# A change to a kernel

A Trainium2 kernel in raw Bass. Each change is traced through the code before it is run; then its result is given, and at the end why.

## The inputs

From the reference program:

~~~python
kernel_name = 'mk_gps_d1_gnn_r8_1a441d'
~~~

The reference program's inputs, by name, type and shape:

~~~text
x: float32 [6250, 256]
src: int32 [100000]
dst: int32 [100000]
L0_gnn_weight: float32 [256, 256]
L0_gnn_attn_l: float32 [4, 64]
L0_gnn_attn_r: float32 [4, 64]
L0_mix_w_qkv: float32 [1536, 256]
L0_mix_w_out: float32 [256, 512]
L0_mix_b_out: float32 [256]
L0_ffn_router_w1: float32 [256, 128]
L0_ffn_router_b1: float32 [128]
L0_ffn_router_w2: float32 [128, 6]
L0_ffn_router_b2: float32 [6]
L0_ffn_expert_w1: float32 [6, 256, 256]
L0_ffn_expert_b1: float32 [6, 256]
L0_ffn_expert_w2: float32 [6, 256, 256]
L0_ffn_expert_b2: float32 [6, 256]
L0_ffn_expert_w3: float32 [6, 256, 256]
L0_ffn_expert_b3: float32 [6, 256]
~~~

## The kernel

This version passes the check below. Parts that the changes do not touch are left out, as marked.

~~~python
import concourse.bass as bass
from concourse import mybir
from contextlib import ExitStack
FP32 = mybir.dt.float32
FP32R = mybir.dt.float32r
I32 = mybir.dt.int32
ALU = mybir.AluOpType
ACT = mybir.ActivationFunctionType
AX = mybir.AxisListType
N, D = 6250, 256
GH, GC = 4, 64
MH, MC = 8, 64
MI = MH * MC
E, F, RH = 6, 256, 128
EPS = 1e-5
P = 125
T = N // P
KC = D // 128
CH = 5
CHUNKS = T // CH
XB = 4
PR = T // 2
KB, VB, LAG = 4, 3, 3
XTW = D + GH
GW = D + 2 * GH
SQ = MC + 1
Q = 10
SIZES = (4, 5, 5, 4, 4, 3)
ENDS = tuple(sum(SIZES[:g + 1]) for g in range(len(SIZES)))
GROUPS = len(SIZES)
RB = 4
SLOTS = 5
S = 128
HB = 2
REG = N + S
EP = 8
NT = (N + E * (S - 1)) // S
PAIRS = NT // HB
U = 7
U1 = 5
EL = 3
ROW = D + 6
C_NMR, C_R, C_W, C_TOK, C_POS = D, D + 1, D + 2, D + 4, D + 5
ROW1 = D + ROW
SKIP = 1 << 20
LW = KC * F
EW = 3 * LW
ROUNDS = 3 * E
AL_STEPS, R_STEPS = 6, 20
ROUTE_STEPS = (0, 1, 9, 14)
ROUTE = {end - 1: g for g, end in enumerate(ENDS)}
STATS_AT = {c: max(0, -(-(CH * c - 7) // 2)) for c in range(2, CHUNKS)}
PREP_EPS, PREP_BO, PREP_W = 1, 15, 20
POOL_C = 14
def group_of(i):
    return next(g for g in range(GROUPS) if i < ENDS[g])
def tiles_of(g):
    return range(2 * (ENDS[g] - SIZES[g]), 2 * ENDS[g])
def gps_layer(nc, x, src, dst, w_kv, w_q, w_oT, b_out, w_g, a_l, a_r, rw1, rb1, rw2, rb2,
              ew1, eb1, ew2, eb2, ew3, eb3, out):
    ctx = ExitStack()
    with ctx:
        def sb(name, shape, dt=FP32):
            return ctx.enter_context(nc.sbuf_tensor(name, shape, dt))
        def sem(name):
            return ctx.enter_context(nc.semaphore(name))
        def placed(name, shape, dt=FP32):
            at = -(-nc.sbuf_base // 32) * 32
            return sb(name, shape, dt), at
        def over(name, shape, at, dt=FP32):
            return nc.alloc_sbuf_tensor_at(name, shape, dt, offset=at)[:, :]
        xt_tab = nc.dram_tensor("xt_tab", (N, XTW), FP32, kind="Internal").ap()
        al_tab = nc.dram_tensor("al_tab", (N, GH), FP32, kind="Internal").ap()
        tab0 = nc.dram_tensor("tab0", (E * REG + S, ROW), FP32, kind="Internal").ap()
        tab1 = nc.dram_tensor("tab1", (E * REG + S, ROW1), FP32, kind="Internal").ap()
        wt_h = nc.dram_tensor("wt_h", (E, 128, EW), FP32, kind="Internal").ap()
        wt_l = nc.dram_tensor("wt_l", (E, 128, EW), FP32, kind="Internal").ap()
# ... lines 78 to 93 left out
        skip_rows = sb("skip_rows", [128, ROW1])
# ... lines 95 to 97 left out
        work = sb("work", [128, 6 * MI])
# ... lines 99 to 156 left out
        NTT = NT
        NM = -(-N // S)
# ... lines 159 to 170 left out
        tab_row = sb("tab_row", [1, 2, NTT], I32)
        tab_e = sb("tab_e", [1, 2, NTT], I32)
        fill = sb("fill", [1, 2, EP], I32)
        rb = [(arena, weight_in)[u >= U1][:, at:at + HB * ROW1].rearrange("p (b n) -> p b n", b=HB)
              for u in range(U) for at in (u % U1 * HB * ROW1,)]
        WT = HB * KC * S
        xe = staged[:, 0:2 * HB * D].rearrange("p (a b n) -> p a b n", a=2, b=HB)
        def halves(rows, at):
            return rows[:, at:at + WT].rearrange("p (b c n) -> p b c n", b=HB, c=KC)
        def rows_of(rows, at):
            return rows[:, at:at + HB * F].rearrange("p (b n) -> p b n", b=HB)
        hs1, hs2 = rows_of(work, 0), rows_of(work, HB * F)
        b3w = [rows_of(work, HB * F * (2 + b)) for b in range(2)]
        b3_sb = xring[:, 0:E * D]
# ... lines 185 to 187 left out
        in_h, h1_h, h2_h = [halves(now_h, WT * i) for i in range(3)]
        in_l, h1_l, h2_l = [halves(now_l, WT * i) for i in range(3)]
        be = [over(f"be{q}", [128, E * F], at) for q, at in enumerate((wkv_h_at, wkv_l_at))]
        kv_ps = [ctx.enter_context(nc.psum_tensor(f"kv_ps{b}", [128, 2 * MI], FP32)) for b in range(2)]
        pt = [ctx.enter_context(nc.psum_tensor(f"pt{b}", [128, 512], FP32)) for b in range(2)]
        xt_ps = ctx.enter_context(nc.psum_tensor("xt_ps", [128, 512], FP32))
        d_ps = ctx.enter_context(nc.psum_tensor("d_ps", [128, 512], FP32))
        def quad(bank):
            return bank[:, 0:WT].rearrange("p (b c n) -> p b c n", b=HB, c=KC)
        def two_rows(bank):
            return bank[:, 0:HB * F].rearrange("p (b n) -> p b n", b=HB)
# ... lines 199 to 204 left out
        tin_ps, th1_ps, th2_ps = quad(pt[0]), quad(pt[1]), quad(xt_ps)
        l1_ps, l2_ps = two_rows(banks[0]), two_rows(banks[1])
        l3_ps = [two_rows(banks[2 + b]) for b in range(2)]
# ... lines 208 to 236 left out
        cnt_done, tstep, tab_done, fill_out = sem("cnt_done"), sem("tstep"), sem("tab_done"), [sem(f"fill_out{k}") for k in range(2)]
        fill_ready = sem("fill_ready")
        r_in = [sem(f"r_in{u}") for u in range(U)]
        xe_done, tin_done, in_h_done, in_l_done = sem("xe_done"), sem("tin_done"), sem("in_h_done"), sem("in_l_done")
        l1_done, hs1_done, th1_done = sem("l1_done"), sem("hs1_done"), sem("th1_done")
        h1_h_done, h1_l_done = sem("h1_h_done"), sem("h1_l_done")
        l2_done, hs2_done, th2_done = sem("l2_done"), sem("hs2_done"), sem("th2_done")
        h2_h_done, h2_l_done = sem("h2_h_done"), sem("h2_l_done")
        l3_done, y_done, b3w_ready, b3w_done = sem("l3_done"), sem("y_done"), sem("b3w_ready"), sem("b3w_done")
        z_out = [sem(f"z_out{u}") for u in range(U)]
# ... lines 247 to 250 left out
        STORE = 16 * 3
        WIDE = (slice(0, 112), slice(112, P))
        def loaded(c):
            return x_in[c % XB], 32 * (c // XB + 1)
        def cv_tile(r):
            return 2 + 5 * r // 2
        def scattered(g):
            return 16 * sum(2 * SIZES[a] for a in range(g % RB, g + 1, RB))
        def experts(engine, regs, k, j):
            part = regs[(j // EL) % 2]
            engine.load(part, tab_e[0:1, k, j * HB:(j + EL) * HB])
            return [engine.snap(reg, min_val=0, max_val=E - 1) for reg in part]
        def expert_regs(engine, name):
            return [[engine.alloc_register(f"{name}{h}_{i}") for i in range(EL * HB)] for h in range(2)]
        def tiles(engine, k, regs, step):
            es = {}
            for j in range(-1, PAIRS + 2):
                if has(j) and j % EL == 0:
                    for i, e in enumerate(experts(engine, regs, k, j)):
                        es[j + i // HB, i % HB] = e
                step(j, es)
        def turn(n):
            return n // U
        def uses(u, n):
            return (n - u + U - 1) // U
        def has(j):
            return 0 <= j < PAIRS
        block = ctx.enter_context(nc.Block())
        @block.sync
        def _(sp):
            def chunks(w):
                return w.rearrange("(c p) n -> p c n", p=128)
            def wide(to, frm, signal):
                for part in WIDE:
                    sp.dma_start(to[part], frm[part]).then_inc(signal, 16)
            def put(r):
                e, at = r // 3, (r % 3) * LW
                for tab, half in ((wt_h, cv_h[r % 2].bitcast(FP32)), (wt_l, cv_l[r % 2])):
                    sp.dma_start(tab[e, :, at:at + LW], half).then_inc(cv_out[r % 2], 16)
            def take(r):
                sp.dma_start(cv_raw[r % 2].rearrange("p (c n) -> p c n", c=KC),
                             (ew1, ew2, ew3)[r % 3][r // 3].rearrange("(c p) n -> p c n", p=128)).then_inc(raw_in[r % 2], 16)
            def load_x(c):
                wide(xc[c % XB], x_t[:, c * CH:(c + 1) * CH, :], x_in[c % XB])
# ... lines 295 to 331 left out
            def load_x2(i):
                wide(x2in[:, i % SLOTS, :, :], x_t[:, 2 * i:2 * i + 2, :], x2_in[i % SLOTS])
# ... lines 334 to 337 left out
            for layer, b in enumerate((eb1, eb2)):
                sp.dma_start(be[layer], b.rearrange("e n -> (e n)").partition_broadcast(128)).then_inc(be_in, 16)
            for b in range(2):
                sp.wait_ge(cv_out[b], 16 * ROUNDS)
            for i in range(PR):
# ... lines 343 to 345 left out
                if i % 3 == 2 and i // 3 < E:
                    e = i // 3
                    sp.wait_ge(ma_done, i + 1)
                    for new, tab in ((we_h, wt_h), (we_l, wt_l)):
                        sp.dma_start(new[:, e * EW:(e + 1) * EW].bitcast(FP32), tab[e]).then_inc(we_in, 16)
            sp.wait_ge(y2_done, PR)
            sp.dma_start(b3_sb, eb3.rearrange("e n -> (e n)").partition_broadcast(128)).then_inc(b3_in, 16)
            sp.wait_ge(pool_c, POOL_C)
            for k in range(2):
                tab = (tab0, tab1)[k]
                sp.dma_start(tab[E * REG:E * REG + S, :], skip_rows[:, ROW1 - tab.shape[1]:ROW1]).then_inc(fill_out[k], 16)
            sp.wait_ge(fill_ready, 1)
            end_regs = [sp.alloc_register(f"end{e}") for e in range(E)]
            def fill_up(k):
                tab = (tab0, tab1)[k]
                rows = skip_rows[:, ROW1 - tab.shape[1]:ROW1]
                sp.load(end_regs, fill[0:1, k, 0:E])
                for reg in end_regs:
                    end = sp.snap(reg, min_val=0, max_val=(E - 1) * REG + N)
                    sp.dma_start(tab[bass.ds(end, S), :], rows).then_inc(fill_out[k], 16)
            fill_up(0)
            sp.wait_ge(tab_done, 1)
            sp.wait_ge(fill_out[0], 16 * (E + 1))
            for g in range(GROUPS - RB, GROUPS):
                sp.wait_ge(sc_out[g % RB], scattered(g))
            def load(k, j):
                tab = (tab0, tab1)[k]
                n = k * PAIRS + j
                for h in range(HB):
                    first = sp.value_load(tab_row[0:1, k, j * HB + h:j * HB + h + 1], min_val=0, max_val=E * REG)
                    if h == 0 and turn(n) > 0:
                        sp.wait_ge(z_out[n % U], turn(n) * 16 * HB)
                    sp.dma_start(rb[n % U][:, h, ROW1 - tab.shape[1]:ROW1], tab[bass.ds(first, S), :]).then_inc(r_in[n % U], 16)
            for k in range(2):
                if k == 1:
                    sp.wait_ge(tab_done, 2)
                    for u in range(U):
                        sp.wait_ge(z_out[u], 16 * HB * uses(u, PAIRS))
                    sp.wait_ge(fill_out[1], 16 * (E + 1))
                for j in range(PAIRS):
                    load(k, j)
                    if k == 0 and j == U - 1:
                        fill_up(1)
            for u in range(U):
                sp.wait_ge(z_out[u], 16 * HB * uses(u, 2 * PAIRS))
        @block.gpsimd
        def _(pool):
# ... lines 393 to 396 left out
            for old in (x_h, x_l):
                pool.memset(old[:, :, :, P:128].bitcast(FP32), 0.0).then_inc(pool_c, 1)
            def normal(t):
                c = t // CH
                if t % CH == 0:
                    pool.wait_ge(fin_done, 2 * c + 2)
                if t >= 4:
                    pool.wait_ge(pt_ready, t - 3)
                at = c % 2 * CH + t % CH
                pool.tensor_scalar(xn[:, t % 4, :], xc[c % XB][:, t % CH, :], rs[:, at:at + 1], nmr[:, at:at + 1],
                                   ALU.mult, ALU.add).then_inc(xn_ready, 1)
            def kv_lower(part):
                half, c = part // 2, part % 2
                cols = slice(half * MI, half * MI + MI)
                pool.wait_ge(kv_hd, half + 1)
                pool.tensor_tensor(wkv_l[:, c, cols], kv_raw[:, c, cols], wkv_h[:, c, cols].bitcast(FP32),
                                   ALU.subtract).then_inc(kv_ld, 1)
            for t in range(T):
                normal(t)
# ... lines 416 to 444 left out
            pool.iota(jj[:, :], pattern=[[1, NTT]], base=0, channel_multiplier=0,
                      allow_small_or_imprecise_dtypes=True).then_inc(pool_c, 1)
            pool.memset(skip_rows[:, 0:D + C_TOK], 0.0).then_inc(pool_c, 1)
            pool.iota(skip_rows[:, D + C_TOK:ROW1].bitcast(I32), pattern=[[0, 2]], base=SKIP,
                      channel_multiplier=0).then_inc(pool_c, 1)
            for g in range(GROUPS):
                pool.wait_ge(row_ready, g + 1)
                for j in range(2 * SIZES[g]):
                    pool.indirect_dma_start(out=tab0, out_offset=bass.IndirectOffsetOnAxis(ap=pos0[:, g % RB, j:j + 1], axis=0),
                                            in_=xr[g % RB][:, j, :], in_offset=None).then_inc(sc_out[g % RB], 16)
            for k in range(2):
                def third_bias(j):
                    n = k * PAIRS + j
                    for h in range(HB):
                        row = rb[n % U][:, h, :]
                        pool.wait_ge(b3w_ready, n * HB + h + 1)
                        pool.tensor_tensor(row[:, 0:D], b3w[n % 2][:, h, :], row[:, D:2 * D] if k == 0 else row[:, 0:D],
                                           ALU.add).then_inc(b3w_done, 1)
                def scatter(j):
                    u = (k * PAIRS + j) % U
                    for h in range(HB):
                        pool.wait_ge(y_done, (k * PAIRS + j) * HB + h + 1)
                        if k == 0:
                            pool.indirect_dma_start(
                                out=tab1, out_offset=bass.IndirectOffsetOnAxis(
                                    ap=rb[u][:, h, D + C_POS:D + C_POS + 1].bitcast(I32), axis=0),
                                in_=rb[u][:, h, :], in_offset=None, bounds_check=E * REG - 1, oob_is_err=False
                            ).then_inc(z_out[u], 16)
                        else:
                            pool.indirect_dma_start(
                                out=out, out_offset=bass.IndirectOffsetOnAxis(
                                    ap=rb[u][:, h, D + C_TOK:D + C_TOK + 1].bitcast(I32), axis=0),
                                in_=rb[u][:, h, 0:D], in_offset=None, bounds_check=N - 1, oob_is_err=False
                            ).then_inc(z_out[u], 16)
                for j in range(PAIRS + 2):
                    if has(j):
                        third_bias(j)
                    if has(j - 2):
                        scatter(j - 2)
        @block.scalar
        def _(act):
            def stdev(c):
                part = slice(c % 2 * CH, c % 2 * CH + CH)
                act.wait_ge(ag_done, (c + 1) * CH)
                act.activation(sd[:, part], mv[:, part, 1], ACT.Sqrt, bias=eps_sb[0:P, 0:1]).then_inc(sd_done, 1)
            def upper(i):
                act.wait_ge(pt_ready, 2 * i + 2)
                act.activation(x_h[:, 2 * i:2 * i + 2, :, 0:P], quad(pt[i % 2])[:, :, :, 0:P], ACT.Copy).then_inc(xh_ready, 1)
            def table(t):
                act.wait_ge(xt_ready, t + 1)
                if t % CH == 0 and t >= 2 * CH:
                    act.wait_ge(xt_out[t // CH % 2], STORE * (t // CH // 2))
                act.activation(xts[:, t % (2 * CH), :], banks[t % 4][0:P, 0:GW], ACT.Copy).then_inc(xts_done, 1)
            act.wait_ge(prep, PREP_EPS)
            stdev(0)
            act.wait_ge(wg_c, 1)
            act.activation(wg_h[:, :, :], wg_raw, ACT.Copy).then_inc(wg_hd, 1)
            upper(0)
            stdev(1)
# ... lines 504 to 521 left out
            def exps():
                act.activation(al[:, 2, :, :], al[:, 1, :, :], ACT.Exp).then_inc(ex_done, 1)
# ... lines 524 to 553 left out
            def step(i):
                if 0 <= i - 2 < PR:
                    act.wait_ge(rh_done, i - 1)
                    act.activation(rhT[:, :], rh_ps[:, 0:2 * P], ACT.Relu, bias=rb1_sb[:, 0:1]).then_inc(rhT_done, 1)
                if i < PR:
                    part = slice(i % 2 * 2, i % 2 * 2 + 2)
                    act.wait_ge(ag2_done, 2 * i + 2)
                    act.activation(sd[:, part], mv[:, part, 1], ACT.Sqrt, bias=eps_sb[0:P, 0:1]).then_inc(sd2_done, 1)
                if 0 <= i - 1 < PR:
                    g, q = group_of(i - 1), (i - 1) % 2
                    act.wait_ge(fin2_done, 2 * i)
                    if i >= 3:
                        act.wait_ge(t2_done, i - 2)
                    for h in range(2):
                        row = xr[g % RB][:, 2 * (i - 1) + h - tiles_of(g)[0], :]
                        act.activation(xnr[:, q, h, :], row[:, 0:D], ACT.Identity, bias=row[:, C_NMR:C_NMR + 1],
                                       scale=row[:, C_R:C_R + 1]).then_inc(xn2_done, 1)
                    act.wait_ge(t2_done, i)
                    act.activation(xTr[:, :, :, 0:P], quad(pt[q])[:, :, :, 0:P], ACT.Copy).then_inc(xT2_done, 1)
                if i - 2 in ROUTE:
                    b = ROUTE[i - 2]
                    n = 2 * SIZES[b]
                    act.wait_ge(lgx_ready, b + 1)
                    act.activation(lg[:, 2, 0:n, :], lg[:, 1, 0:n, :], ACT.Exp).then_inc(ex2_done, 1)
                if i - 4 in ROUTE:
                    b = ROUTE[i - 4]
                    n = 2 * SIZES[b]
                    act.wait_ge(d_ready, b + 1)
                    act.activation(tw[:, 5, 0:n], tw[:, 4, 0:n], ACT.Exp).then_inc(ex3_done, 1)
            for i in range(PR + 6):
                step(i)
            act.wait_ge(tab_done, 2)
            act_e = expert_regs(act, "act_e")
            act.wait_ge(b3_in, 16)
            for k in range(2):
                def normal(j):
                    n = k * PAIRS + j
                    act.wait_ge(r_in[n % U], 16 * HB * (turn(n) + 1))
                    for h in range(HB):
                        row = rb[n % U][:, h, :]
                        act.activation(xe[:, j % 2, h, :], row[:, D:2 * D], ACT.Identity,
                                       bias=row[:, D + C_NMR:D + C_NMR + 1],
                                       scale=row[:, D + C_R:D + C_R + 1]).then_inc(xe_done, 1)
                def third_bias(j, es):
                    n = k * PAIRS + j
                    if n >= 2:
                        act.wait_ge(b3w_done, (n - 1) * HB)
                    for h in range(HB):
                        w = D + C_W + k
                        act.activation(b3w[n % 2][:, h, :], b3_sb[:, bass.ds(es[j, h] * D, D)], ACT.Copy,
                                       scale=rb[n % U][:, h, w:w + 1]).then_inc(b3w_ready, 1)
                def step(j, es):
                    done = k * PAIRS + j + 1
                    if has(j + 1):
                        act.wait_ge(tin_done, done + 1)
                        act.activation(in_h, tin_ps, ACT.Copy).then_inc(in_h_done, 1)
                    if has(j + 2):
                        normal(j + 2)
                    if has(j):
                        act.wait_ge(th1_done, done)
                        act.activation(h1_h, th1_ps, ACT.Relu).then_inc(h1_h_done, 1)
                    if has(j - 1):
                        act.wait_ge(th2_done, done - 1)
                        act.activation(h2_h, th2_ps, ACT.Relu).then_inc(h2_h_done, 1)
                    if has(j):
                        third_bias(j, es)
                normal(0)
                tiles(act, k, act_e, step)
        @block.vector
        def _(dve):
            done = [0]
            def link(ins):
                done[0] += 1
                ins.then_inc(prep, 1)
                dve.wait_ge(prep, done[0])
            def bc(ap, n):
                return ap.unsqueeze(len(ap.shape)).to_broadcast([*ap.shape, n])
            def stats(tt):
# ... lines 632 to 643 left out
            def finish(c):
# ... lines 645 to 649 left out
                dve.wait_ge(fin_done, 2 * c + 1)
                dve.scalar_tensor_tensor(nmr[:, part], mv[:, part, 0], -1.0, rs[:, part], ALU.mult, ALU.mult).then_inc(fin_done, 1)
            def lower(i):
                dve.wait_ge(xh_ready, i + 1)
# ... lines 654 to 747 left out
            def lower_cv(r):
                dve.wait_ge(cvh_done, r + 1)
                dve.tensor_tensor(cv_l[r % 2], cv_raw[r % 2], cv_h[r % 2].bitcast(FP32), ALU.subtract).then_inc(cvl_done, 1)
# ... lines 751 to 884 left out
            tlink(dve.tensor_tensor(cnt[:, :, :], ends_ps, ebase[0:1, :, :], ALU.subtract))
            dve.tensor_copy(fill[:, :, :], ends_ps).then_inc(fill_ready, 1)
            ce = cnt[:, :, :].rearrange("p k e -> p (k e)")
            nc_v = ncmp.rearrange("p k e m -> p (k e) m")
# ... lines 889 to 893 left out
            for k in range(2):
# ... lines 895 to 904 left out
                tlink(dve.tensor_copy(tab_row[:, k, :], tf[:, 6, k, :]))
                dve.tensor_copy(tab_e[:, k, :], tf[:, 7, k, :]).then_inc(tab_done, 1)
            dve.wait_ge(tab_done, 2)
            dve_e = expert_regs(dve, "dve_e")
            dve.wait_ge(be_in, 32)
            for k in range(2):
                def plus_bias(rows, outp, layer, j, es, finished):
                    for h in range(HB):
                        dve.tensor_tensor(rows[:, h, :], outp[:, h, :], be[layer][:, bass.ds(es[j, h] * F, F)], ALU.add).then_inc(finished, 1)
                def plus_rows(j):
                    n = k * PAIRS + j
                    dve.wait_ge(l3_done, n + 1)
                    dve.wait_ge(b3w_done, (n + 1) * HB)
                    for h in range(HB):
                        row, w = rb[n % U][:, h, :], D + C_W + k
                        dve.scalar_tensor_tensor(row[:, 0:D], l3_ps[n % 2][:, h, :], row[:, w:w + 1], row[:, 0:D],
                                                 ALU.mult, ALU.add).then_inc(y_done, 1)
                def step(j, es):
                    done = k * PAIRS + j + 1
                    if has(j):
                        dve.wait_ge(l1_done, done)
                        plus_bias(hs1, l1_ps, 0, j, es, hs1_done)
                    if has(j + 1):
                        dve.wait_ge(in_h_done, done + 1)
                        dve.tensor_tensor(in_l, tin_ps, in_h.bitcast(FP32), ALU.subtract).then_inc(in_l_done, 1)
                    if has(j - 1):
                        dve.wait_ge(l2_done, done - 1)
                        plus_bias(hs2, l2_ps, 1, j - 1, es, hs2_done)
                    if has(j):
                        dve.wait_ge(h1_h_done, done)
                        dve.scalar_tensor_tensor(h1_l, th1_ps, 0.0, h1_h.bitcast(FP32), ALU.max, ALU.subtract).then_inc(h1_l_done, 1)
                    if has(j - 2):
                        plus_rows(j - 2)
                    if has(j - 1):
                        dve.wait_ge(h2_h_done, done - 1)
                        dve.scalar_tensor_tensor(h2_l, th2_ps, 0.0, h2_h.bitcast(FP32), ALU.max, ALU.subtract).then_inc(h2_l_done, 1)
                tiles(dve, k, dve_e, step)
        @block.tensor
        def _(pe):
            pe.wait_ge(pool_c, 4)
            def turn_in(i):
                for h in range(2):
# ... lines 947 to 951 left out
                    last.then_inc(pt_ready, 1)
            def product(outp, t, w_h, w_l):
                for c in range(KC):
                    pe.matmul(outp, x_h[:, t, c, :], w_h(c), start=c == 0, stop=False)
# ... lines 956 to 1069 left out
            pe.wait_ge(we_in, 32 * E)
            pe.wait_ge(tab_done, 2)
            pe_e = expert_regs(pe, "pe_e")
            def turned(outp, rows):
                for h in range(HB):
                    for c in range(KC):
                        last = pe.transpose(outp[:, h, c, :], rows[:, h, c * 128:(c + 1) * 128], ident[:, :])
                return last
            def expert_layer(outp, layer, hi, lo, e):
                at = e * EW + layer * LW
                for c in range(KC):
                    w = bass.ds(at + c * F, F)
                    pe.matmul(outp, hi[:, c, :], we_h[:, w], start=c == 0, stop=False)
                    pe.matmul(outp, hi[:, c, :], we_l[:, w], start=False, stop=False)
                    last = pe.matmul(outp, lo[:, c, :], we_h[:, w], start=False, stop=c == KC - 1)
                return last
            for k in range(2):
                def step(j, es):
                    done = k * PAIRS + j + 1
                    if has(j):
                        pe.wait_ge(in_l_done, done)
                        for h in range(HB):
                            last = expert_layer(l1_ps[:, h, :], 0, in_h[:, h, :, :], in_l[:, h, :, :], es[j, h])
                        last.then_inc(l1_done, 1)
                    if has(j + 1):
                        pe.wait_ge(xe_done, (done + 1) * HB)
                        turned(tin_ps, xe[:, (j + 1) % 2, :, :]).then_inc(tin_done, 1)
                    if has(j - 1):
                        pe.wait_ge(h1_l_done, done - 1)
                        for h in range(HB):
                            last = expert_layer(l2_ps[:, h, :], 1, h1_h[:, h, :, :], h1_l[:, h, :, :], es[j - 1, h])
                        last.then_inc(l2_done, 1)
                    if has(j):
                        pe.wait_ge(hs1_done, done * HB)
                        turned(th1_ps, hs1).then_inc(th1_done, 1)
                    if has(j - 2):
                        n = done - 3
                        pe.wait_ge(h2_l_done, n + 1)
                        if n >= 2:
                            pe.wait_ge(y_done, (n - 1) * HB)
                        for h in range(HB):
                            last = expert_layer(l3_ps[n % 2][:, h, :], 2, h2_h[:, h, :, :], h2_l[:, h, :, :], es[j - 2, h])
                        last.then_inc(l3_done, 1)
                    if has(j - 1):
                        pe.wait_ge(hs2_done, (done - 1) * HB)
                        turned(th2_ps, hs2).then_inc(th2_done, 1)
                tiles(pe, k, pe_e, step)
def kernel(**inputs):
    import numpy as np
    import concourse.bacc as bacc
    from concourse.bass_utils import run_bass_kernel_spmd as run
    wqkv = np.asarray(inputs["L0_mix_w_qkv"])
    given = {
        "x": inputs["x"], "src": inputs["src"], "dst": inputs["dst"],
        "w_kv": wqkv[MI:].T, "w_q": wqkv[:MI], "w_oT": np.asarray(inputs["L0_mix_w_out"]).T,
        "b_out": inputs["L0_mix_b_out"], "w_g": inputs["L0_gnn_weight"],
        "a_l": inputs["L0_gnn_attn_l"], "a_r": inputs["L0_gnn_attn_r"],
        "rw1": inputs["L0_ffn_router_w1"], "rb1": inputs["L0_ffn_router_b1"],
        "rw2": inputs["L0_ffn_router_w2"], "rb2": inputs["L0_ffn_router_b2"],
        "ew1": inputs["L0_ffn_expert_w1"], "eb1": inputs["L0_ffn_expert_b1"],
        "ew2": inputs["L0_ffn_expert_w2"], "eb2": inputs["L0_ffn_expert_b2"],
        "ew3": inputs["L0_ffn_expert_w3"], "eb3": inputs["L0_ffn_expert_b3"],
    }
    nc = bacc.Bacc("TRN2", target_bir_lowering=False, num_devices=1)
    arrays, aps = {}, []
    for name, a in given.items():
        a = np.ascontiguousarray(a)
        arrays[f"in_{name}"] = a
        aps.append(nc.dram_tensor(f"in_{name}", a.shape, mybir.dt.from_np(a.dtype), kind="ExternalInput").ap())
    out = nc.dram_tensor("out_x", (N, D), FP32, kind="ExternalOutput").ap()
    gps_layer(nc, *aps, out)
    r = run(nc, [arrays], core_ids=[0])
    return r.results[0]["out_x"]
~~~

## The check

Each version is built for the chip and then run in the instruction-level simulator with its race detector on. The run must end, and the outputs must be finite and agree with the reference within bounds. A version can fail by a data race, a semaphore race, a deadlock, NaN or inf, wrong values, a read of memory that it has not written, or a refusal by the build. The simulator fills memory that was never written with NaN and refuses most reads of bytes that still belong to an earlier tile.

## Change 1, to the kernel above

~~~diff
--- before.py
+++ after.py
@@ -42,6 +42,9 @@
 ROW = D + 6
 C_NMR, C_R, C_W, C_TOK, C_POS = D, D + 1, D + 2, D + 4, D + 5
 ROW1 = D + ROW
+ALL = 2 * PAIRS
+AHEAD = 5
+YB = 4
 SKIP = 1 << 20
 LW = KC * F
 EW = 3 * LW
@@ -72,7 +75,8 @@
         xt_tab = nc.dram_tensor("xt_tab", (N, XTW), FP32, kind="Internal").ap()
         al_tab = nc.dram_tensor("al_tab", (N, GH), FP32, kind="Internal").ap()
         tab0 = nc.dram_tensor("tab0", (E * REG + S, ROW), FP32, kind="Internal").ap()
-        tab1 = nc.dram_tensor("tab1", (E * REG + S, ROW1), FP32, kind="Internal").ap()
+        tab1 = nc.dram_tensor("tab1", (E * REG + S, ROW), FP32, kind="Internal").ap()
+        half = nc.dram_tensor("half", (E * REG + S, D), FP32, kind="Internal").ap()
         wt_h = nc.dram_tensor("wt_h", (E, 128, EW), FP32, kind="Internal").ap()
         wt_l = nc.dram_tensor("wt_l", (E, 128, EW), FP32, kind="Internal").ap()
         ident = sb("ident", [128, 128])
@@ -180,7 +184,7 @@
         def rows_of(rows, at):
             return rows[:, at:at + HB * F].rearrange("p (b n) -> p b n", b=HB)
         hs1, hs2 = rows_of(work, 0), rows_of(work, HB * F)
-        b3w = [rows_of(work, HB * F * (2 + b)) for b in range(2)]
+        yw = [rows_of(work, HB * F * (2 + b)) for b in range(YB)]
         b3_sb = xring[:, 0:E * D]
         we_h, we_l = over("we_h", [128, E * EW], x_h_at, FP32R), over("we_l", [128, E * EW], x_l_at, FP32R)
         now_h, now_l = [over(f"now_{q}", [128, 3 * WT], at + 4 * E * EW, FP32R)
@@ -235,14 +239,14 @@
         sc_out = [sem(f"sc_out{b}") for b in range(RB)]
         we_in, be_in, b3_in = sem("we_in"), sem("be_in"), sem("b3_in")
         cnt_done, tstep, tab_done, fill_out = sem("cnt_done"), sem("tstep"), sem("tab_done"), [sem(f"fill_out{k}") for k in range(2)]
-        fill_ready = sem("fill_ready")
-        r_in = [sem(f"r_in{u}") for u in range(U)]
+        fill_ready, second_out = sem("fill_ready"), [sem(f"second_out{u}") for u in range(U)]
+        r_in, p_in = [sem(f"r_in{u}") for u in range(U)], [sem(f"p_in{u}") for u in range(U)]
         xe_done, tin_done, in_h_done, in_l_done = sem("xe_done"), sem("tin_done"), sem("in_h_done"), sem("in_l_done")
         l1_done, hs1_done, th1_done = sem("l1_done"), sem("hs1_done"), sem("th1_done")
         h1_h_done, h1_l_done = sem("h1_h_done"), sem("h1_l_done")
         l2_done, hs2_done, th2_done = sem("l2_done"), sem("hs2_done"), sem("th2_done")
         h2_h_done, h2_l_done = sem("h2_h_done"), sem("h2_l_done")
-        l3_done, y_done, b3w_ready, b3w_done = sem("l3_done"), sem("y_done"), sem("b3w_ready"), sem("b3w_done")
+        l3_done, y_done, b3w_ready, xb_done, sum_done = sem("l3_done"), sem("y_done"), sem("b3w_ready"), sem("xb_done"), sem("sum_done")
         z_out = [sem(f"z_out{u}") for u in range(U)]
         x_t = x.rearrange("(p t) n -> p t n", t=T)
         xt_t = xt_tab.rearrange("(p t) n -> p t n", t=T)
@@ -256,25 +260,30 @@
             return 2 + 5 * r // 2
         def scattered(g):
             return 16 * sum(2 * SIZES[a] for a in range(g % RB, g + 1, RB))
-        def experts(engine, regs, k, j):
-            part = regs[(j // EL) % 2]
+        def experts(engine, regs, n):
+            k, j = n // PAIRS, n % PAIRS
+            part = regs[(n // EL) % 2]
             engine.load(part, tab_e[0:1, k, j * HB:(j + EL) * HB])
             return [engine.snap(reg, min_val=0, max_val=E - 1) for reg in part]
         def expert_regs(engine, name):
             return [[engine.alloc_register(f"{name}{h}_{i}") for i in range(EL * HB)] for h in range(2)]
-        def tiles(engine, k, regs, step):
+        def tiles(engine, regs, step):
             es = {}
-            for j in range(-1, PAIRS + 2):
-                if has(j) and j % EL == 0:
-                    for i, e in enumerate(experts(engine, regs, k, j)):
-                        es[j + i // HB, i % HB] = e
-                step(j, es)
+            for n in range(-1, ALL + 2):
+                if has(n) and n % EL == 0:
+                    for i, e in enumerate(experts(engine, regs, n)):
+                        es[n + i // HB, i % HB] = e
+                step(n, es)
         def turn(n):
             return n // U
-        def uses(u, n):
-            return (n - u + U - 1) // U
-        def has(j):
-            return 0 <= j < PAIRS
+        def has(n):
+            return 0 <= n < ALL
+        def halves_in(n):
+            return len(range(n % U + -(-(PAIRS - n % U) // U) * U, n + 1, U))
+        def emptied(n):
+            return z_out[n % U], 16 * HB * (turn(n) + 1)
+        def copied(u, n):
+            return second_out[u], 16 * HB * len(range(u, n + 1, U))
         block = ctx.enter_context(nc.Block())
         @block.sync
         def _(sp):
@@ -353,12 +362,12 @@
             sp.wait_ge(pool_c, POOL_C)
             for k in range(2):
                 tab = (tab0, tab1)[k]
-                sp.dma_start(tab[E * REG:E * REG + S, :], skip_rows[:, ROW1 - tab.shape[1]:ROW1]).then_inc(fill_out[k], 16)
+                sp.dma_start(tab[E * REG:E * REG + S, :], skip_rows[:, D:ROW1]).then_inc(fill_out[k], 16)
             sp.wait_ge(fill_ready, 1)
             end_regs = [sp.alloc_register(f"end{e}") for e in range(E)]
             def fill_up(k):
                 tab = (tab0, tab1)[k]
-                rows = skip_rows[:, ROW1 - tab.shape[1]:ROW1]
+                rows = skip_rows[:, D:ROW1]
                 sp.load(end_regs, fill[0:1, k, 0:E])
                 for reg in end_regs:
                     end = sp.snap(reg, min_val=0, max_val=(E - 1) * REG + N)
@@ -368,26 +377,39 @@
             sp.wait_ge(fill_out[0], 16 * (E + 1))
             for g in range(GROUPS - RB, GROUPS):
                 sp.wait_ge(sc_out[g % RB], scattered(g))
-            def load(k, j):
-                tab = (tab0, tab1)[k]
-                n = k * PAIRS + j
+            def load_rows(n):
+                k, j = n // PAIRS, n % PAIRS
                 for h in range(HB):
                     first = sp.value_load(tab_row[0:1, k, j * HB + h:j * HB + h + 1], min_val=0, max_val=E * REG)
-                    if h == 0 and turn(n) > 0:
-                        sp.wait_ge(z_out[n % U], turn(n) * 16 * HB)
-                    sp.dma_start(rb[n % U][:, h, ROW1 - tab.shape[1]:ROW1], tab[bass.ds(first, S), :]).then_inc(r_in[n % U], 16)
-            for k in range(2):
-                if k == 1:
-                    sp.wait_ge(tab_done, 2)
-                    for u in range(U):
-                        sp.wait_ge(z_out[u], 16 * HB * uses(u, PAIRS))
-                    sp.wait_ge(fill_out[1], 16 * (E + 1))
-                for j in range(PAIRS):
-                    load(k, j)
-                    if k == 0 and j == U - 1:
-                        fill_up(1)
-            for u in range(U):
-                sp.wait_ge(z_out[u], 16 * HB * uses(u, 2 * PAIRS))
+                    if h == 0 and n >= U:
+                        sp.wait_ge(*emptied(n - U))
+                        if n - U < PAIRS:
+                            sp.wait_ge(*copied(n % U, n - U))
+                    if h == 0 and n == PAIRS:
+                        sp.wait_ge(tab_done, 2)
+                        sp.wait_ge(fill_out[1], 16 * (E + 1))
+                        for u in range(U):
+                            sp.wait_ge(*copied(u, PAIRS - 1))
+                    sp.dma_start(rb[n % U][:, h, D:ROW1], (tab0, tab1)[k][bass.ds(first, S), :]).then_inc(r_in[n % U], 16)
+            def load_half(n):
+                for h in range(HB):
+                    j = (n - PAIRS) * HB + h
+                    first = sp.value_load(tab_row[0:1, 1, j:j + 1], min_val=0, max_val=E * REG)
+                    sp.dma_start(rb[n % U][:, h, 0:D], half[bass.ds(first, S), :]).then_inc(p_in[n % U], 16)
+            late = PAIRS
+            for n in range(ALL):
+                load_rows(n)
+                if n == U - 1:
+                    fill_up(1)
+                if n >= PAIRS + U - 1:
+                    while late < min(n - 3, ALL):
+                        load_half(late)
+                        late += 1
+            while late < ALL:
+                load_half(late)
+                late += 1
+            for n in range(ALL - U, ALL):
+                sp.wait_ge(*emptied(n))
         @block.gpsimd
         def _(pool):
             pool.memset(ident[:, :], 0.0).then_inc(pool_c, 1)
@@ -452,35 +474,55 @@
                 for j in range(2 * SIZES[g]):
                     pool.indirect_dma_start(out=tab0, out_offset=bass.IndirectOffsetOnAxis(ap=pos0[:, g % RB, j:j + 1], axis=0),
                                             in_=xr[g % RB][:, j, :], in_offset=None).then_inc(sc_out[g % RB], 16)
-            for k in range(2):
-                def third_bias(j):
-                    n = k * PAIRS + j
-                    for h in range(HB):
-                        row = rb[n % U][:, h, :]
-                        pool.wait_ge(b3w_ready, n * HB + h + 1)
-                        pool.tensor_tensor(row[:, 0:D], b3w[n % 2][:, h, :], row[:, D:2 * D] if k == 0 else row[:, 0:D],
-                                           ALU.add).then_inc(b3w_done, 1)
-                def scatter(j):
-                    u = (k * PAIRS + j) % U
-                    for h in range(HB):
-                        pool.wait_ge(y_done, (k * PAIRS + j) * HB + h + 1)
-                        if k == 0:
-                            pool.indirect_dma_start(
-                                out=tab1, out_offset=bass.IndirectOffsetOnAxis(
-                                    ap=rb[u][:, h, D + C_POS:D + C_POS + 1].bitcast(I32), axis=0),
-                                in_=rb[u][:, h, :], in_offset=None, bounds_check=E * REG - 1, oob_is_err=False
-                            ).then_inc(z_out[u], 16)
-                        else:
-                            pool.indirect_dma_start(
-                                out=out, out_offset=bass.IndirectOffsetOnAxis(
-                                    ap=rb[u][:, h, D + C_TOK:D + C_TOK + 1].bitcast(I32), axis=0),
-                                in_=rb[u][:, h, 0:D], in_offset=None, bounds_check=N - 1, oob_is_err=False
-                            ).then_inc(z_out[u], 16)
-                for j in range(PAIRS + 2):
-                    if has(j):
-                        third_bias(j)
-                    if has(j - 2):
-                        scatter(j - 2)
+            def second_rows(n):
+                u = n % U
+                pool.wait_ge(r_in[u], 16 * HB * (turn(n) + 1))
+                for h in range(HB):
+                    pool.indirect_dma_start(
+                        out=tab1, out_offset=bass.IndirectOffsetOnAxis(
+                            ap=rb[u][:, h, D + C_POS:D + C_POS + 1].bitcast(I32), axis=0),
+                        in_=rb[u][:, h, D:ROW1], in_offset=None, bounds_check=E * REG - 1, oob_is_err=False
+                    ).then_inc(second_out[u], 16)
+            def put_half(n):
+                u = n % U
+                for h in range(HB):
+                    pool.wait_ge(y_done, n * HB + h + 1)
+                    pool.indirect_dma_start(
+                        out=half, out_offset=bass.IndirectOffsetOnAxis(
+                            ap=rb[u][:, h, D + C_POS:D + C_POS + 1].bitcast(I32), axis=0),
+                        in_=yw[n % YB][:, h, :], in_offset=None, bounds_check=E * REG - 1, oob_is_err=False
+                    ).then_inc(z_out[u], 16)
+            def residual(n):
+                pool.wait_ge(r_in[n % U], 16 * HB * (turn(n) + 1))
+                for h in range(HB):
+                    pool.wait_ge(b3w_ready, n * HB + h + 1)
+                    pool.tensor_tensor(yw[n % YB][:, h, :], yw[n % YB][:, h, :], rb[n % U][:, h, D:2 * D],
+                                       ALU.add).then_inc(xb_done, 1)
+            def put_rows(n):
+                u = n % U
+                pool.wait_ge(p_in[u], 16 * HB * halves_in(n))
+                for h in range(HB):
+                    row = rb[u][:, h, :]
+                    at = (n - PAIRS) * HB + h + 1
+                    pool.wait_ge(y_done, n * HB + h + 1)
+                    pool.tensor_tensor(row[:, 0:D], yw[n % YB][:, h, :], row[:, 0:D], ALU.add).then_inc(sum_done, 1)
+                    pool.wait_ge(sum_done, at)
+                    pool.indirect_dma_start(
+                        out=out, out_offset=bass.IndirectOffsetOnAxis(
+                            ap=row[:, D + C_TOK:D + C_TOK + 1].bitcast(I32), axis=0),
+                        in_=row[:, 0:D], in_offset=None, bounds_check=N - 1, oob_is_err=False
+                    ).then_inc(z_out[u], 16)
+            for n in range(AHEAD):
+                second_rows(n)
+            for n in range(PAIRS):
+                put_half(n)
+                if n + AHEAD < PAIRS:
+                    second_rows(n + AHEAD)
+            residual(PAIRS)
+            for n in range(PAIRS, ALL):
+                if n + 1 < ALL:
+                    residual(n + 1)
+                put_rows(n)
         @block.scalar
         def _(act):
             def stdev(c):
@@ -585,40 +627,40 @@
             act.wait_ge(tab_done, 2)
             act_e = expert_regs(act, "act_e")
             act.wait_ge(b3_in, 16)
-            for k in range(2):
-                def normal(j):
-                    n = k * PAIRS + j
-                    act.wait_ge(r_in[n % U], 16 * HB * (turn(n) + 1))
-                    for h in range(HB):
-                        row = rb[n % U][:, h, :]
-                        act.activation(xe[:, j % 2, h, :], row[:, D:2 * D], ACT.Identity,
-                                       bias=row[:, D + C_NMR:D + C_NMR + 1],
-                                       scale=row[:, D + C_R:D + C_R + 1]).then_inc(xe_done, 1)
-                def third_bias(j, es):
-                    n = k * PAIRS + j
-                    if n >= 2:
-                        act.wait_ge(b3w_done, (n - 1) * HB)
-                    for h in range(HB):
-                        w = D + C_W + k
-                        act.activation(b3w[n % 2][:, h, :], b3_sb[:, bass.ds(es[j, h] * D, D)], ACT.Copy,
-                                       scale=rb[n % U][:, h, w:w + 1]).then_inc(b3w_ready, 1)
-                def step(j, es):
-                    done = k * PAIRS + j + 1
-                    if has(j + 1):
-                        act.wait_ge(tin_done, done + 1)
-                        act.activation(in_h, tin_ps, ACT.Copy).then_inc(in_h_done, 1)
-                    if has(j + 2):
-                        normal(j + 2)
-                    if has(j):
-                        act.wait_ge(th1_done, done)
-                        act.activation(h1_h, th1_ps, ACT.Relu).then_inc(h1_h_done, 1)
-                    if has(j - 1):
-                        act.wait_ge(th2_done, done - 1)
-                        act.activation(h2_h, th2_ps, ACT.Relu).then_inc(h2_h_done, 1)
-                    if has(j):
-                        third_bias(j, es)
-                normal(0)
-                tiles(act, k, act_e, step)
+            def normal(n):
+                act.wait_ge(r_in[n % U], 16 * HB * (turn(n) + 1))
+                for h in range(HB):
+                    row = rb[n % U][:, h, :]
+                    act.activation(xe[:, n % 2, h, :], row[:, D:2 * D], ACT.Identity,
+                                   bias=row[:, D + C_NMR:D + C_NMR + 1],
+                                   scale=row[:, D + C_R:D + C_R + 1]).then_inc(xe_done, 1)
+            def third_bias(n, es):
+                if n >= YB:
+                    old = n - YB
+                    if old < PAIRS:
+                        act.wait_ge(*emptied(old))
+                    else:
+                        act.wait_ge(sum_done, (old - PAIRS + 1) * HB)
+                for h in range(HB):
+                    w = D + C_W + n // PAIRS
+                    act.activation(yw[n % YB][:, h, :], b3_sb[:, bass.ds(es[n, h] * D, D)], ACT.Copy,
+                                   scale=rb[n % U][:, h, w:w + 1]).then_inc(b3w_ready, 1)
+            def step(n, es):
+                if has(n + 1):
+                    act.wait_ge(tin_done, n + 2)
+                    act.activation(in_h, tin_ps, ACT.Copy).then_inc(in_h_done, 1)
+                if has(n + 2):
+                    normal(n + 2)
+                if has(n):
+                    act.wait_ge(th1_done, n + 1)
+                    act.activation(h1_h, th1_ps, ACT.Relu).then_inc(h1_h_done, 1)
+                if has(n - 1):
+                    act.wait_ge(th2_done, n)
+                    act.activation(h2_h, th2_ps, ACT.Relu).then_inc(h2_h_done, 1)
+                if has(n):
+                    third_bias(n, es)
+            normal(0)
+            tiles(act, act_e, step)
         @block.vector
         def _(dve):
             done = [0]
@@ -907,38 +949,38 @@
             dve.wait_ge(tab_done, 2)
             dve_e = expert_regs(dve, "dve_e")
             dve.wait_ge(be_in, 32)
-            for k in range(2):
-                def plus_bias(rows, outp, layer, j, es, finished):
-                    for h in range(HB):
-                        dve.tensor_tensor(rows[:, h, :], outp[:, h, :], be[layer][:, bass.ds(es[j, h] * F, F)], ALU.add).then_inc(finished, 1)
-                def plus_rows(j):
-                    n = k * PAIRS + j
-                    dve.wait_ge(l3_done, n + 1)
-                    dve.wait_ge(b3w_done, (n + 1) * HB)
-                    for h in range(HB):
-                        row, w = rb[n % U][:, h, :], D + C_W + k
-                        dve.scalar_tensor_tensor(row[:, 0:D], l3_ps[n % 2][:, h, :], row[:, w:w + 1], row[:, 0:D],
-                                                 ALU.mult, ALU.add).then_inc(y_done, 1)
-                def step(j, es):
-                    done = k * PAIRS + j + 1
-                    if has(j):
-                        dve.wait_ge(l1_done, done)
-                        plus_bias(hs1, l1_ps, 0, j, es, hs1_done)
-                    if has(j + 1):
-                        dve.wait_ge(in_h_done, done + 1)
-                        dve.tensor_tensor(in_l, tin_ps, in_h.bitcast(FP32), ALU.subtract).then_inc(in_l_done, 1)
-                    if has(j - 1):
-                        dve.wait_ge(l2_done, done - 1)
-                        plus_bias(hs2, l2_ps, 1, j - 1, es, hs2_done)
-                    if has(j):
-                        dve.wait_ge(h1_h_done, done)
-                        dve.scalar_tensor_tensor(h1_l, th1_ps, 0.0, h1_h.bitcast(FP32), ALU.max, ALU.subtract).then_inc(h1_l_done, 1)
-                    if has(j - 2):
-                        plus_rows(j - 2)
-                    if has(j - 1):
-                        dve.wait_ge(h2_h_done, done - 1)
-                        dve.scalar_tensor_tensor(h2_l, th2_ps, 0.0, h2_h.bitcast(FP32), ALU.max, ALU.subtract).then_inc(h2_l_done, 1)
-                tiles(dve, k, dve_e, step)
+            def plus_bias(rows, outp, layer, n, es, finished):
+                for h in range(HB):
+                    dve.tensor_tensor(rows[:, h, :], outp[:, h, :], be[layer][:, bass.ds(es[n, h] * F, F)], ALU.add).then_inc(finished, 1)
+            def weighted(n):
+                dve.wait_ge(l3_done, n + 1)
+                if n < PAIRS:
+                    dve.wait_ge(b3w_ready, (n + 1) * HB)
+                else:
+                    dve.wait_ge(xb_done, (n - PAIRS + 1) * HB)
+                for h in range(HB):
+                    w = D + C_W + n // PAIRS
+                    dve.scalar_tensor_tensor(yw[n % YB][:, h, :], l3_ps[n % 2][:, h, :], rb[n % U][:, h, w:w + 1], yw[n % YB][:, h, :],
+                                             ALU.mult, ALU.add).then_inc(y_done, 1)
+            def step(n, es):
+                if has(n):
+                    dve.wait_ge(l1_done, n + 1)
+                    plus_bias(hs1, l1_ps, 0, n, es, hs1_done)
+                if has(n + 1):
+                    dve.wait_ge(in_h_done, n + 2)
+                    dve.tensor_tensor(in_l, tin_ps, in_h.bitcast(FP32), ALU.subtract).then_inc(in_l_done, 1)
+                if has(n - 1):
+                    dve.wait_ge(l2_done, n)
+                    plus_bias(hs2, l2_ps, 1, n - 1, es, hs2_done)
+                if has(n):
+                    dve.wait_ge(h1_h_done, n + 1)
+                    dve.scalar_tensor_tensor(h1_l, th1_ps, 0.0, h1_h.bitcast(FP32), ALU.max, ALU.subtract).then_inc(h1_l_done, 1)
+                if has(n - 2):
+                    weighted(n - 2)
+                if has(n - 1):
+                    dve.wait_ge(h2_h_done, n)
+                    dve.scalar_tensor_tensor(h2_l, th2_ps, 0.0, h2_h.bitcast(FP32), ALU.max, ALU.subtract).then_inc(h2_l_done, 1)
+            tiles(dve, dve_e, step)
         @block.tensor
         def _(pe):
             pe.wait_ge(pool_c, 4)
@@ -1083,37 +1125,35 @@
                     pe.matmul(outp, hi[:, c, :], we_l[:, w], start=False, stop=False)
                     last = pe.matmul(outp, lo[:, c, :], we_h[:, w], start=False, stop=c == KC - 1)
                 return last
-            for k in range(2):
-                def step(j, es):
-                    done = k * PAIRS + j + 1
-                    if has(j):
-                        pe.wait_ge(in_l_done, done)
-                        for h in range(HB):
-                            last = expert_layer(l1_ps[:, h, :], 0, in_h[:, h, :, :], in_l[:, h, :, :], es[j, h])
-                        last.then_inc(l1_done, 1)
-                    if has(j + 1):
-                        pe.wait_ge(xe_done, (done + 1) * HB)
-                        turned(tin_ps, xe[:, (j + 1) % 2, :, :]).then_inc(tin_done, 1)
-                    if has(j - 1):
-                        pe.wait_ge(h1_l_done, done - 1)
-                        for h in range(HB):
-                            last = expert_layer(l2_ps[:, h, :], 1, h1_h[:, h, :, :], h1_l[:, h, :, :], es[j - 1, h])
-                        last.then_inc(l2_done, 1)
-                    if has(j):
-                        pe.wait_ge(hs1_done, done * HB)
-                        turned(th1_ps, hs1).then_inc(th1_done, 1)
-                    if has(j - 2):
-                        n = done - 3
-                        pe.wait_ge(h2_l_done, n + 1)
-                        if n >= 2:
-                            pe.wait_ge(y_done, (n - 1) * HB)
-                        for h in range(HB):
-                            last = expert_layer(l3_ps[n % 2][:, h, :], 2, h2_h[:, h, :, :], h2_l[:, h, :, :], es[j - 2, h])
-                        last.then_inc(l3_done, 1)
-                    if has(j - 1):
-                        pe.wait_ge(hs2_done, (done - 1) * HB)
-                        turned(th2_ps, hs2).then_inc(th2_done, 1)
-                tiles(pe, k, pe_e, step)
+            def step(n, es):
+                if has(n):
+                    pe.wait_ge(in_l_done, n + 1)
+                    for h in range(HB):
+                        last = expert_layer(l1_ps[:, h, :], 0, in_h[:, h, :, :], in_l[:, h, :, :], es[n, h])
+                    last.then_inc(l1_done, 1)
+                if has(n + 1):
+                    pe.wait_ge(xe_done, (n + 2) * HB)
+                    turned(tin_ps, xe[:, (n + 1) % 2, :, :]).then_inc(tin_done, 1)
+                if has(n - 1):
+                    pe.wait_ge(h1_l_done, n)
+                    for h in range(HB):
+                        last = expert_layer(l2_ps[:, h, :], 1, h1_h[:, h, :, :], h1_l[:, h, :, :], es[n - 1, h])
+                    last.then_inc(l2_done, 1)
+                if has(n):
+                    pe.wait_ge(hs1_done, (n + 1) * HB)
+                    turned(th1_ps, hs1).then_inc(th1_done, 1)
+                if has(n - 2):
+                    m = n - 2
+                    pe.wait_ge(h2_l_done, m + 1)
+                    if m >= 2:
+                        pe.wait_ge(y_done, (m - 1) * HB)
+                    for h in range(HB):
+                        last = expert_layer(l3_ps[m % 2][:, h, :], 2, h2_h[:, h, :, :], h2_l[:, h, :, :], es[m, h])
+                    last.then_inc(l3_done, 1)
+                if has(n - 1):
+                    pe.wait_ge(hs2_done, n * HB)
+                    turned(th2_ps, hs2).then_inc(th2_done, 1)
+            tiles(pe, pe_e, step)
 def kernel(**inputs):
     import numpy as np
     import concourse.bacc as bacc
~~~

### Trace

1. Hunks in order.
- Constants: `ALL = 2 * PAIRS`, `AHEAD = 5`, `YB = 4`.
- DRAM: `tab1` narrows from ROW1 to ROW columns. A new `half` is (E*REG+S, D).
- SBUF: the two `b3w` buffers become four `yw` buffers in `work`.
- Semaphores: `second_out`, `p_in`, `xb_done` and `sum_done` are new, and `b3w_done` goes.
- Helpers: `experts`, `tiles` and `has` run on one index n over both rounds. `halves_in`, `emptied` and `copied` are new.
- sync: the fills use `skip_rows[:, D:ROW1]`. `load_rows` and `load_half` replace `load`.
- gpsimd: `second_rows`, `put_half`, `residual` and `put_rows` replace the bias and the scatters.
- scalar, vector, tensor: one continuous loop, with y accumulated in `yw`.

2. Numbers. NT = (6250 + 6*127)//128 = 54, PAIRS = 27, ALL = 54, U = 7, EL = 3. `yw` slot 3 starts at 512*5 = 2560 and ends at 3072, which is 6*MI, so it fits `work`. `hs1` and `hs2` take 0 to 1024, so they do not overlap it. The load at n = 27 is aligned because 27 % 3 = 0. Register halves go by (n//EL)%2, and step n reaches back only to n-2, so the half being rewritten is no longer used.

3. Does the second-round table read come before its table is made? At n = 27, `sp.value_load(tab_row[0:1, k, ...])` stands ahead of `sp.wait_ge(tab_done, 2)`. But load 26 has already waited for `emptied(19)`. That needs `put_half(19)`, which waits on `y_done`, which the vector engine raises only after its own `dve.wait_ge(tab_done, 2)`. The chain orders the read.

4. Is `tab1` complete when read? Before load 27, sync waits for `fill_out[1]` at 16*7 and for `copied(u, 26)` over all seven u. `copied` counts each slot's use up to 26, for example u = 0 at 0, 7, 14, 21, so 4*32 = 128. Full counts mean that the data landed. `second_rows` writes rows below each expert's end and `fill_up(1)` rows from the end on, provided the positions are contiguous; `ranks` is left out, so that is taken from how `fill` holds the ends.

5. Are the `rb` slots reused too soon? Load n waits for `emptied(n-U)`, and in the first round for `copied` too. `emptied(n)` covers `put_half` or `put_rows`, which follow `y_done`. That follows the vector engine's read of the weight column, the bias on scalar and the normalization. For n = 7 to 33 the `second_out` wait covers the scatter reading `rb[u][:, h, D:ROW1]`. Every reader is ordered.

6. Is a `yw` slot overwritten? `third_bias(n)` for n >= 4 waits for `emptied(n-4)` while that index is below 27, so the DMA has read the slot. At n = 31 it waits for `sum_done` >= 2, the two sums of pair 27. The second-round chain on the slot is bias, `b3w_ready`, `residual`, `xb_done` (2 at pair 27), `weighted`, `y_done`, sum. Each link has its wait. Operands on gpsimd are all in SBUF, so the ban on PSUM there is kept.

7. Can it deadlock at the turn between rounds? Load 33 waits for `emptied(26)`. `weighted(26)` runs at vector step 28, where scalar needs rows only up to 30, and load 30 needs `emptied(23)`. After load 33, `late` runs 27, 28, 29, since min(33-3, 54) = 30. `put_rows(27)` can then go, which frees load 34. Later, half m follows load m+4, which needs `emptied(m-3)`. `third_bias(m+4)` needs `sum_done` of m, and scalar before it needs load m+6, which needs `emptied(m-1)`. Every such chain leads back to a smaller index. At the end the tail loop loads 50 to 53. No cycle.

8. Is `half` read before the scatters land? By load 33 sync has waited for `emptied(0)` to `emptied(26)`, so all 54 half scatters are complete. The columns 0:D of slot n%U are free: for n = 34 load 34 waited for `emptied(27)`. `halves_in(33)` counts 33 alone in residue 5, that is 1; `halves_in(34)` counts 27 and 34, that is 2. These agree with the 32 increments each.

9. Who writes each row of `half` that is read? The only writer printed is `put_half`, at positions from column `D + C_POS`. Its padding rows carry SKIP = 1<<20, beyond `bounds_check=E * REG - 1`, and are dropped. So only positions holding a token's second choice get written.

10. The reader takes whole tiles: `rb[n % U][:, h, 0:D], half[bass.ds(first, S), :]`, 128 rows. The last tile of an expert runs past its end unless its count is a multiple of 128. 6250 is not a multiple of 128 (48*128 = 6144, remainder 106), so at least one expert in round two has a partial tile. With 54 tiles in the table, any spare tile can point at E*REG, and no writer reaches those rows of `half` either.

11. Were those rows covered before? Yes. The old `tab1` was ROW1 wide and the fill `skip_rows[:, ROW1 - tab.shape[1]:ROW1]` put zeros in its first D columns, from `pool.memset(skip_rows[:, 0:D + C_TOK], 0.0)`. The new fill `skip_rows[:, D:ROW1]` goes to `tab0` and `tab1` only, and `tab1` no longer holds the partial sums. No printed line fills `half`, and the diff adds no fill of it elsewhere.

12. What follows? DRAM that was never written holds NaN in the simulator. `load_half` reads it for `rb` columns 0:D on padding partitions, and `pool.tensor_tensor(row[:, 0:D], yw[n % YB][:, h, :], row[:, 0:D], ALU.add)` would compute with it. Its result would be NaN there. The output itself stays clean: the padding rows' token index is SKIP and `bounds_check=N - 1` drops them. The fault is therefore an unwritten read and NaN on the way, not a wrong output.

13. Remaining places. The weight column is `D + C_W + n // PAIRS`, matching the old offset with k. The sum is first weighted output plus second plus the row x, as before in a different order. The tensor engine's l3 banks still wait for `y_done` at (m-1)*2. The name `half` is also a local in `put` and `kv_lower`; nested functions keep it local.

14. Weighing. Ordering, counts and progress hold in the printed lines. The certain defect is the padding rows of `half`, met first at the last partial tile of round two. It should be reported as NaN met on the way, or as an unwritten read. A pass remains possible only if the check lets NaN travel through rows that are dropped. The forecast is failure by NaN.

Verdict before the run: it produces NaN or inf (chance of passing: 27 in 100).

### Result

The version produced NaN or inf.

~~~text
NonfiniteError: half has 24064 nan elements, 73.4375%
~~~

## Trying a fix

Steps 10 to 12 found this. The 24064 NaN elements are 73.4375% of 32768, one 128 by 256 read of `half`: 94 unwritten rows and 34 written. Repair must put zeros past each second-round end and in the spare block at `E * REG`, and count those writes before `load_half`.

~~~diff
--- before.py
+++ after.py
@@ -364,4 +364,5 @@
                 tab = (tab0, tab1)[k]
                 sp.dma_start(tab[E * REG:E * REG + S, :], skip_rows[:, D:ROW1]).then_inc(fill_out[k], 16)
+            sp.dma_start(half[E * REG:E * REG + S, :], skip_rows[:, 0:D]).then_inc(fill_out[1], 16)
             sp.wait_ge(fill_ready, 1)
             end_regs = [sp.alloc_register(f"end{e}") for e in range(E)]
@@ -373,4 +374,6 @@
                     end = sp.snap(reg, min_val=0, max_val=(E - 1) * REG + N)
                     sp.dma_start(tab[bass.ds(end, S), :], rows).then_inc(fill_out[k], 16)
+                    if k == 1:
+                        sp.dma_start(half[bass.ds(end, S), :], skip_rows[:, 0:D]).then_inc(fill_out[1], 16)
             fill_up(0)
             sp.wait_ge(tab_done, 1)
@@ -388,5 +391,5 @@
                     if h == 0 and n == PAIRS:
                         sp.wait_ge(tab_done, 2)
-                        sp.wait_ge(fill_out[1], 16 * (E + 1))
+                        sp.wait_ge(fill_out[1], 16 * 2 * (E + 1))
                         for u in range(U):
                             sp.wait_ge(*copied(u, PAIRS - 1))
~~~

Seven zero blocks cover everything a tile of `half` can reach past its written rows, and `put_half` stays below the ends, so the writes are disjoint. `fill_out[1]` now totals 14 increments of 16, or 224, which sync awaits before the first `load_half`. The risk is a later fault in round two, which the NaN cut short; its traced waits and counts agree, so a pass is likely. Chance of passing: 88 in 100.

The patched version passed the check.

The run confirms that `half` was the fault and that three hunks together close it; none was tested alone, and the patched version was not run on a chip. The patch cures the unwritten read and keeps the change's single loop over both rounds; load 27 now also waits for seven more small writes. The sentence before the patch, "Repair must put zeros", is too strong: any finite value would do, since those sums reach only dropped rows.

## Why change 1 failed

The deciding rule is the simulator's: memory never written holds NaN, as the check states, and a whole-tile read takes in rows whose results are later dropped. Before the change the zeros from `skip_rows` in the first D columns of the wide `tab1` protected these rows.

By the code a chip's output would be unharmed (not run). Padding rows join only a row-wise addition, and `bounds_check=N - 1` drops their store.

On a chip. Only the checker objects to this; by the code and the pages no harm to the result on a chip follows (not run).

The trace in hindsight. The forecast of NaN was right for the real cause. Steps 9 to 11 decided it: a sole writer, whole-tile reads and the lost zero fill.

Step 14 is false in "met first at the last partial tile of round two". `load_half` climbs in order, so the earliest tile with unwritten rows comes first. Its 34 written rows also show that it is not a lone partial tile, which would hold the 106 of step 10.

Step 4 rested on `ranks`, which is left out, and so does the patch's claim that `put_half` stays below the ends; the passing run agrees with both, but the printed lines do not prove them. The result settles step 14's doubt whether NaN in dropped rows is tolerated: it is not. The patched version passed, so no second fault was hidden behind this one for the check.

To carry over. When a change moves some columns of a padded table into a new DRAM tensor, check that the padding fill moves too, since whole-tile reads reach rows that the scatter drops, even where the results are later discarded.
